# A change to a kernel

A Trainium2 kernel in raw Bass. Each change is traced through the code before it is run; then its result is given, and at the end why.

## The inputs

The reference program's inputs, by name, type and shape:

~~~text
L0_attn_x: float32 [8, 256, 256]
L0_attn_w_qkv: float32 [768, 256]
L0_attn_w_lr: float32 [6, 256]
L0_attn_w_o: float32 [256, 256]
L0_attn_w0: float32 [2, 128, 128]
L0_attn_w1: float32 [2, 128, 128]
L0_attn_w2: float32 [2, 128, 128]
L0_attn_o_norm_w: float32 [128]
L0_ffn_gate_w: float32 [16, 256]
L0_ffn_w13: float32 [16, 352, 256]
L0_ffn_w2: float32 [16, 256, 176]
L0_ffn_sw13: float32 [704, 256]
L0_ffn_sw2: float32 [256, 352]
L0_c: float32 [8, 256]
L0_wmod: float32 [256, 1536]
~~~

## The kernel

This version passes the check below. Parts that the changes do not touch are left out, as marked.

~~~python
import math
import struct
from contextlib import ExitStack
import concourse.bass as bass
from concourse import mybir
F32 = mybir.dt.float32
F32R = mybir.dt.float32r
BF16 = mybir.dt.bfloat16
ALU = mybir.AluOpType
ACT = mybir.ActivationFunctionType
AX = mybir.AxisListType
P = 128
B, L, D = 8, 256, 256
T = B * L
NT = T // P
TPB = L // P
BLK = 512
NBLK = T // BLK
KC = D // P
NH, HD = 2, 128
QKV = 3 * D
NLR = 3 * NH
# ... lines 23 to 25 left out
E, I, TOPK = 16, 176, 6
# ... lines 27 to 29 left out
CPG = 5
# ... lines 31 to 44 left out
SA, CA, GA, SB_, CB, GB = range(6)
# ... lines 46 to 51 left out
def build(nc, x_d, c_d, wmod_d, qkvw_d, w02_d, w1_d, wnat_d, wo_d, onw_d, gate_d, ident_d, moew_d, comb_d, out_d):
    ctx = ExitStack()
    with ctx:
# ... lines 55 to 83 left out
        qk = at("qk", [P, 2 * NH, NT, P], F32, R_q)
        v = at("v", [P, NH, NT, P], F32, R_v)
        qT = at("qT", [P, NH, T], F32, R_qT)
# ... lines 87 to 111 left out
        (wmod2, garow, gaab, gasg), end = carve(R_wo, [
            ("wmod2", [P, KC, 4 * D], F32), ("garow", [B, D], F32), ("gaab", [B, D], F32), ("gasg", [B, D], F32)])
# ... lines 114 to 122 left out
        s_sb, hid, dhb, dgb, kl0, kl2, vl1 = ([tb[i], tb[7 + i]] for i in range(7))
# ... lines 124 to 141 left out
        (raw,), end = carve(R_tmp + 20480, [("raw", [P, 2, WCOLS], F32)])
        assert end <= R_wo
        ident = sb("ident", [P, P], F32)
# ... lines 145 to 147 left out
        woT = sb("woT", [P, NH, D], F32)
# ... lines 149 to 155 left out
        scT = sb("scT", [P, KC, B], F32)
        modc = sb("modc", [P, 6, KC, B], F32)
        gab = sb("gab", [P, KC, B], F32)
        gsg = sb("gsg", [P, KC, B], F32)
        onw = sb("onw", [P, 1], F32)
        eps = sb("eps", [P, 1], F32)
        zero = sb("zero", [P, 1], F32)
# ... lines 163 to 170 left out
        rn = sb("rn", [P, 2 * NH, NT], F32)
        lrz = sb("lrz", [P, NT, NLR], F32)
        lra = sb("lra", [P, NT, NLR], F32)
        lrs = sb("lrs", [P, NT, NLR], F32)
        lrq = sb("lrq", [P, NT, NLR], F32)
        lrp = sb("lrp", [P, NT, NLR], F32)
        lr = sb("lr", [P, NT, NLR], F32)
# ... lines 178 to 194 left out
        banks = [ctx.enter_context(nc.psum_tensor(f"ps{i}", [P, 2 * BLK], F32)) for i in range(4)]
        def bank(i):
            return banks[i // 2][:, (i % 2) * BLK:(i % 2 + 1) * BLK]
        S = {n: sem(n) for n in (
# ... lines 199 to 205 stand in the diff
            "f_ps", "f_sum", "f_norm", "f_b", "f_inv", "x_init", "x_init_p", "t0_ps", "t0_a", "t0_v", "t_ps", "t_sb", "a_ps", "a_sb", "b_ps", "b_sb", "x_ps", "x_sb",
            "w_ok", "wt_ps", "wt_sb", "wsq_ok", "rss_ok", "rsq_ok", "ws_pow", "ws_chain", "ws_pool", "w_scale", "w_scale_p",
            "gh_ps", "g_ok", "gh_ok", "o_ps", "o_ok", "osq_ok", "oss_ps", "oss_v", "rr_ok", "y_ps", "x1a", "x1_ok",
            "x1t_ps", "x1t_ok", "stat2", "agg2", "var2", "rs2_ok", "xn2_ok", "tr2_ps", "h2_ok", "hi_ok", "lo_ok",
            "lg_ps", "rt", "rt_sub", "rt_ex", "cmb_ok", "cmb_ps", "combT_ok", "st_comb", "ld_cw0", "ld_cw1", "ld_cw2",
            "w_hi", "w_prep", "e_up", "e_sg", "e_a", "e_p", "e_hi", "e_lo", "e_dn", "y_acc")}
# ... lines 212 to 220 left out
        def gate_ps(i):
            return up_bank(i)[:, :, 0, :]
        def hid_ps(i):
# ... lines 224 to 229 stand in the diff
            return bank(6 + m % 2).bitcast(BF16)[:, 0:BLK].rearrange("p (a d) -> p a d", d=P)
        FIRST_T = [4, 5, 2, 3, 4, 5, 6, 7, 6, 7, 6, 7]
        TURN_AT = {1: (6,), 2: (7, 8), 5: (9,), 8: (10,), 9: (11,)}
# ... lines 233 to 235 left out
        def first_xt_ps(g):
            return bank(FIRST_T[g]).bitcast(BF16)[:, 0:BLK].rearrange("p (a d) -> p a d", d=P)
        def frob_ps(b):
            return bank(1)[:, 0:6] if b in (B - 3, B - 2) else bank(7)[:, 3 * P:3 * P + 6]
        NU = NWG * NBLK * CPG
        def unit(n):
            wg, blk, c = n // (NBLK * CPG), n // CPG % NBLK, n % CPG
            return wg, blk, c, slice(blk * BLK, (blk + 1) * BLK)
        def is_shared(n):
            return unit(n)[0] * CPG + unit(n)[2] < SHARED
# ... lines 246 to 248 left out
        for n in routed:
            r0 = (unit(n)[0] * CPG + unit(n)[2] - SHARED) * P
# ... lines 251 to 261 left out
        def _(sp):
            sp.dma_start(cT[:, :, :], c_d).then_inc(S["ld_c"], 16)
            sp.dma_start(x[:, 0:2, :], x_d[:, 0:2, :]).then_inc(S["ld_x0"], 16)
            sp.dma_start(x[:, 2:4, :], x_d[:, 2:4, :]).then_inc(S["ld_xa"], 16)
            for c in range(KC):
                sp.dma_start(qkvw[:, c, :], qkvw_d[:, c, :]).then_inc(S[f"ld_qkv{c}"], 16)
            sp.dma_start(x[:, 4:8, :], x_d[:, 4:8, :]).then_inc(S["ld_xb"], 16)
            sp.dma_start(x[:, 8:, :], x_d[:, 8:, :]).then_inc(S["ld_xc"], 16)
            sp.dma_start(w02[:, :, :], w02_d).then_inc(S["ld_w"], 16)
            sp.dma_start(w1s[:, :, :], w1_d).then_inc(S["ld_w"], 16)
            sp.dma_start(gatew[:, :, :], gate_d).then_inc(S["ld_w"], 16)
            sp.dma_start(wnat[:, :, :], wnat_d).then_inc(S["ld_wn"], 16)
# ... lines 274 to 291 stand in the diff
                for half in range(2):
                    if n == half * (NBLK // 2) * CPG:
                        sp.wait_ge(S["ld_ga"], 16 * NH)
                        sp.wait_ge(S["combT_ok"], 2 * (half + 1))
                        cols = slice(half * T // 2, (half + 1) * T // 2)
                        sp.dma_start(comb_d[:, cols], combT[:, cols]).then_inc(S["st_comb"], 16)
                        sp.wait_ge(S["st_comb"], 16 * (half + 1))
                if n in turn:
                    k = turn[n]
                    if k >= 3:
                        sp.wait_ge(S["e_p"], routed[k - 3] + 1)
                    else:
                        sp.wait_ge(S["y_ps"], NT)
                    for e, p0, p1 in pieces[k]:
                        sp.dma_start(cw[p0:p1, k % 3, :], comb_d[e, tok].partition_broadcast(p1 - p0)).then_inc(S[f"ld_cw{k % 3}"], 16)
                step = n % (NBLK * CPG) - 4
                if step >= 0 and step % 2 == 0 and step // 2 < CPG and wg + 1 < NWG:
                    weights((wg + 1) * CPG + step // 2)
            for i in range(NBLK):
                for c in range(KC):
                    sp.wait_ge(S["y_acc"], 2 * KC * ((NWG - 1) * NBLK + i) + 2 * (c + 1))
                    sp.dma_start(out_d[:, c, i * BLK:(i + 1) * BLK], x1T[:, c, i * BLK:(i + 1) * BLK]).then_inc(S["st_out"], 16)
            sp.wait_ge(S["st_out"], 16 * NBLK * KC)
        @block.gpsimd
        def _(po):
# ... lines 317 to 321 left out
            def h1_low(b):
                po.wait_ge(S["h1_hi"], b + 1)
                if b >= 2:
                    po.wait_ge(S["qkv_ps"], TPB * (b - 1))
# ... lines 326 to 336 left out
            for blk in range(NBLK):
                tiles = slice(blk * 4, blk * 4 + 4)
                po.wait_ge(S["ss_ok"], 4 * (blk + 1))
                exps = half[:, 0:NH * 4].rearrange("p (a t) -> p a t", a=NH)
                po.tensor_tensor(qkn[:, NH:, tiles], ss[:, NH:, tiles], exps, ALU.pow).then_inc(S["nrm_k"], 1)
                po.tensor_tensor(qkn[:, 0:NH, tiles], ss[:, 0:NH, tiles], exps, ALU.pow).then_inc(S["nrm_q"], 1)
                po.wait_ge(S["nrm_ok"], 2 * (blk + 1))
                for t in range(blk * 4, blk * 4 + 4):
                    q_t = qk[:, 0:NH, t, :]
                    po.tensor_tensor(q_t, q_t, bc(rn[:, 0:NH, t:t + 1], P), ALU.mult).then_inc(S["sc_q"], 1)
# ... lines 347 to 351 left out
                if blk == NBLK - 2:
                    po.wait_ge(S["wn_ss"], 6)
                    po.tensor_tensor(wnorm[:, :], wss[:, :], half[:, 0:6], ALU.pow).then_inc(S["wn_ok"], 1)
            def frobenius(b, last):
# ... lines 356 to 359 left out
                po.tensor_scalar(fnb[:, m], fnb[:, m], 1e-7, None, ALU.add).then_inc(S["f_b"], 1)
            def x_init(b):
                m = slice(6 * b, 6 * b + 6)
                po.wait_ge(S["f_inv"], b + 1)
                po.tensor_tensor(X[:, m, :], X[:, m, :], bc(finv[:, m].rearrange("p (a o) -> p a o", o=1), P), ALU.mult).then_inc(S["x_init_p"], 1)
            def key_rates(b):
                i, t = b % 2, b * TPB
                if b >= 2:
                    po.wait_ge(S["dw_ps"], b - 1)
                for h in range(NH):
                    for dst, j in ((kl0, 0), (kl2, 2)):
                        out = dst[i][:, :, :].rearrange("p (t h) d -> p t h d", h=NH)[:, :, h, :]
                        po.tensor_tensor(out, qk[:, NH + h, t:t + TPB, :], bc(lr[:, t:t + TPB, 3 * h + j:3 * h + j + 1], P),
                                         ALU.mult).then_inc(S["b_kl"], 1)
# ... lines 374 to 376 left out
            def gate_of(dst, mag, sign, done, base):
                po.tensor_scalar(sign, dst, 0.0, 2.0, ALU.is_ge, ALU.mult).then_inc(done, 1)
                po.wait_ge(done, base + 1)
                po.tensor_scalar(sign, sign, -1.0, None, ALU.add).then_inc(done, 1)
                po.wait_ge(done, base + 2)
                po.tensor_tensor(mag, sign, dst, ALU.mult).then_inc(done, 1)
                po.wait_ge(done, base + 3)
                po.tensor_scalar(mag, mag, 0.25, None, ALU.max).then_inc(done, 1)
# ... lines 385 to 399 stand in the diff
                    frobenius(0, 1)
            frobenius(2, 3)
            frobenius(4, 5)
            x_init(4)
            x_init(5)
# ... lines 405 to 410 stand in the diff
                    if wg == 0:
                        po.wait_ge(S["x_init"], ON_POOL)
                        po.wait_ge(S["x_init_p"], B - ON_POOL)
                        po.wait_ge(S["dw_ps"], B)
                    elif wg == 1:
                        po.wait_ge(S["y_ps"], NT)
                        po.wait_ge(S["tr2_ps"], B)
                    else:
                        po.wait_ge(S["e_dn"], (wg - 1) * NBLK * CPG)
                po.wait_ge(S[f"ld_raw{j % 2}"], 16 * (j // 2 + 1))
                po.tensor_copy(whi[wg % 2][:, c, :], raw[:, j % 2, :]).then_inc(S["w_hi"], 1)
                po.wait_ge(S["w_hi"], j + 1)
                po.tensor_tensor(wlo[wg % 2][:, c, :], raw[:, j % 2, :], whi[wg % 2][:, c, :].bitcast(F32),
                                 ALU.subtract).then_inc(S["w_prep"], 1)
            for j in range(CPG):
# ... lines 426 to 428 left out
            for b in range(B):
                po.tensor_tensor(wog[:, b, :, :], wog[:, b, :, :], woT[:, :, :], ALU.mult).then_inc(S["wog_ok"], 1)
# ... lines 431 to 434 left out
            for g in range(NGRP):
# ... lines 436 to 439 left out
                po.tensor_tensor(wv, wv, X[:, g * MPG:(g + 1) * MPG, :], ALU.add).then_inc(S["w_ok"], 1)
            def row_scales(b):
# ... lines 442 to 448 left out
                po.tensor_scalar(rowsi[:, m], rowsn[:, m], L2_EPS, None, ALU.add).then_inc(S["ws_pool"], 1)
# ... lines 450 to 452 left out
                po.tensor_tensor(wsc[:, b, :], rowsn[:, m], wnorm[:, :], ALU.mult).then_inc(S["w_scale_p"], 1)
            row_roots(1)
            for b in range(B):
# ... lines 456 to 459 left out
                elif b + 3 < B:
# ... lines 461 to 466 left out
            for j in range(CPG, CH):
                split_weights(j)
        @block.scalar
        def _(ac):
            ac.dma_start(wmod[:, :, :], wmod_d[:, :, 0:2 * D]).then_inc(S["ld_mod"], 16)
            ac.dma_start(ident[:, :], ident_d).then_inc(S["ld_id"], 16)
            ac.wait_ge(S["const"], 3)
            ac.wait_ge(S["ld_c"], 16)
            ac.activation(scT[:, :, :], cT[:, :, :], ACT.Silu, bias=zero[:, :]).then_inc(S["silu_c"], 1)
            def h1_out(b):
# ... lines 477 to 479 left out
                for c in range(KC):
                    ac.activation(h1T[:, b % 2, c, :], bank(b % 2)[:, c * L:(c + 1) * L], ACT.Identity,
                                  scale=modc[:, CA, c, b:b + 1], bias=modc[:, SA, c, b:b + 1]).then_inc(S["h1_ok"], 1)
                ac.wait_ge(S["h1_ok"], KC * (b + 1))
                if b >= 2:
                    ac.wait_ge(S["qkv_ps"], TPB * (b - 1))
                ac.activation(h1hi[:, b % 2, :, :], h1T[:, b % 2, :, :], ACT.Copy).then_inc(S["h1_hi"], 1)
            def turned_out(blk, kind):
                for h in range(NH):
# ... lines 489 to 495 stand in the diff
                if b >= 2:
# ... lines 497 to 509 stand in the diff
                if t == 0:
                    ac.wait_ge(S["ld_id"], 16)
                    ac.activation(identb[:, :], ident[:, :], ACT.Copy).then_inc(S["ident_ok"], 1)
                    for k in range(NS_STEPS):
                        ac.activation(aI[:, k, :], ident[:, :], ACT.Copy, scale=NS[k][0]).then_inc(S["ident_ok"], 1)
                if t < NT:
                    ac.wait_ge(S["qkv_ps"], t + 1)
                    ac.activation(qk[:, :, t, :], bank(4 + t % 2).rearrange("p (a d) -> p a d", d=P), ACT.Silu,
                                  bias=zero[:, :]).then_inc(S["qk_sb"], 1)
# ... lines 519 to 539 stand in the diff
                        ac.wait_ge(S["ld_wn"], 48)
# ... lines 541 to 551 stand in the diff
            def first_turned(g):
                ac.wait_ge(S["t0_ps"], g + 1)
                ac.activation(XT[:, g * MPG:(g + 1) * MPG, :], first_xt_ps(g), ACT.Copy).then_inc(S["t0_a"], 1)
            def grads_out(b):
                for h in range(NH):
                    m = b * 6 + h * 3
                    if h == 0:
                        ac.wait_ge(S["dw_ps"], b + 1)
                    ac.activation(dw[:, m:m + 3, :], bank(6 + h)[:, 0:3 * P].rearrange("p (a d) -> p a d", d=P),
                                  ACT.Copy).then_inc(S["dw_sb"], 1)
            def grad_squares(b, part=range(6)):
                ac.wait_ge(S["xb_ok"], b + 1)
                for m in [b * 6 + k for k in part]:
                    if m:
# ... lines 566 to 580 stand in the diff
                    grads_out(b - 1)
                if b >= 3:
                    sum_out(b - 3)
# ... lines 584 to 592 left out
            def row_squares(b):
# ... lines 594 to 596 left out
                ac.activation(wsq[b % 2][:, :, :], dw[:, 6 * b:6 * b + 6, :], ACT.Square, bias=zero[:, :]).then_inc(S["wsq_ok"], 1)
            for r in range(NGRP * NS_STEPS + 2):
# ... lines 599 to 601 left out
                if n < NGRP * NS_STEPS:
# ... lines 603 to 605 left out
                    ac.activation(Ar[:, n % 2, :], bank(n % 2), ACT.Copy, scale=NS[n // NGRP][1]).then_inc(S["a_sb"], 1)
# ... lines 607 to 610 left out
                if n >= 0:
                    g = n % NGRP
                    ac.wait_ge(S["x_ps"], n + 1)
                    ac.activation(X[:, g * MPG:(g + 1) * MPG, :], bank(4 + n % 2).rearrange("p (a d) -> p a d", d=P),
                                  ACT.Copy).then_inc(S["x_sb"], 1)
                if r == NGRP * NS_STEPS - 5:
                    row_squares(0)
                if r == NGRP * NS_STEPS - 1:
                    ac.activation(warm[:, :], zero[:, :], ACT.Silu, bias=zero[:, :])
            row_squares(1)
            def exponentials(half):
                tiles = slice(half * (NT // 2), (half + 1) * (NT // 2))
                ac.wait_ge(S["rt_sub"], half + 1)
                ac.activation(ex[:, tiles, :], ex[:, tiles, :], ACT.Exp, bias=zero[:, :]).then_inc(S["rt_ex"], 1)
            def combine_out(half):
                ac.wait_ge(S["cmb_ps"], half + 1)
                for i in range(2):
                    blk = 2 * half + i
                    ac.activation(combT[:, blk * BLK:(blk + 1) * BLK], comb_ps(half, i), ACT.Copy).then_inc(S["combT_ok"], 1)
            def gate_out(b):
# ... lines 631 to 634 left out
                for h in range(NH):
                    ac.activation(g_sb[:, b % 2, h, :], bank(2)[:, h * L:(h + 1) * L], ACT.Silu,
                                  scale=wsc[:, b, 3 * h:3 * h + 1], bias=zero[:, :]).then_inc(S["g_ok"], 1)
            def summed_squares(b):
                ac.wait_ge(S["w_ok"], (6 * b + 5) // MPG + 1)
                for m in range(6 * b, 6 * b + 6):
                    if m > 6 * WIDE:
                        ac.wait_ge(S["rsq_ok"], m - 6 * WIDE)
                    ac.activation(junk[:, :], dw[:, m, :], ACT.Square, bias=zero[:, :], accum_out=rows[:, m:m + 1]).then_inc(S["rsq_ok"], 1)
# ... lines 644 to 646 left out
            for s in range(B + 1):
                if s >= 1:
                    ac.wait_ge(S["x1t_ps"], s)
                    ac.activation(x1T[:, :, (s - 1) * L:s * L], bank(6).rearrange("p (c t) -> p c t", c=KC), ACT.Copy).then_inc(S["x1t_ok"], 1)
                if s < B:
# ... lines 652 to 655 left out
                    ac.activation(osq[:, b % 2, :, :], oT[:, b % 2, :, :], ACT.Square, bias=zero[:, :]).then_inc(S["osq_ok"], 1)
# ... lines 657 to 663 left out
                if b >= 0:
                    tok = slice(b * L, (b + 1) * L)
                    ac.wait_ge(S["mod2_ok"], 6)
                    ac.wait_ge(S["tr2_ps"], b + 1)
                    for c in range(KC):
                        ac.activation(h2T[:, c, tok], bank(1)[:, c * L:(c + 1) * L], ACT.Identity,
                                      scale=modc[:, CB, c, b:b + 1], bias=modc[:, SB_, c, b:b + 1]).then_inc(S["h2_ok"], 1)
                    ac.wait_ge(S["h2_ok"], KC * (b + 1))
                    ac.wait_ge(S["rsq_ok"], 6 * (min(B, b + 6) - WIDE))
                    ac.activation(h2hi[:, :, tok], h2T[:, :, tok], ACT.Copy).then_inc(S["hi_ok"], 1)
            def high(n):
# ... lines 675 to 677 left out
                ac.activation(ahi[:, n % 4, :], pm[:, n % 3, :], ACT.Copy).then_inc(S["e_hi"], 1)
            for n in range(NU):
# ... lines 680 to 686 left out
                ac.activation(sgm[:, n % 2, :], gate_bank(n), ACT.Silu, bias=zero[:, :]).then_inc(S["e_sg"], 1)
# ... lines 688 to 691 left out
        def _(pe_):
            mm = pe_.matmul
            def modulation(js, out, w, j0):
                for j in js:
                    for c in range(KC):
                        for kc in range(KC):
                            last = mm(out[:, (j * KC + c) * B:(j * KC + c + 1) * B],
                                      w[:, kc, (j - j0) * D + c * P:(j - j0) * D + (c + 1) * P], scT[:, kc, :], start=(kc == 0), stop=(kc == KC - 1))
                last.then_inc(S["mod_ps"], 1)
            def spin(count):
                for _ in range(count):
                    mm(bank(7)[:, 0:P], ones[:, :], ones[:, :], start=True, stop=True)
            def xn_turned(b):
# ... lines 705 to 707 left out
                for c in range(KC):
                    for tl in range(TPB):
                        last = pe_.transpose(bank(b % 2)[:, c * L + tl * P:c * L + (tl + 1) * P], xn[:, (b * TPB + tl) % 4, c * P:(c + 1) * P], ident[:, :])
                last.then_inc(S["tr_ps"], 1)
# ... lines 712 to 731 stand in the diff
                pe_.wait_ge(S["at_sb_a"], 2 * NH * (b * TPB // 4 + 1))
                if b == 0:
                    pe_.wait_ge(S["h1_ok"], KC * B)
# ... lines 735 to 742 stand in the diff
                    for h in range(NH):
                        tok = (b * TPB + tl) * P
                        mm(up_bank(i)[:, tl * NH + h, :, :], kT[:, h, tok:tok + P],
                           w02[:, h, :].rearrange("p (g d) -> p g d", g=2), start=True, stop=True)
                        last = mm(dh_ps(i)[:, tl * NH + h, :], vT[:, h, tok:tok + P], w1s[:, h, :], start=True, stop=True)
                last.then_inc(S["up_ps"], 1)
            pe_.wait_ge(S["const"], 3)
            spin(11)
            pe_.wait_ge(S["silu_c"], 1)
            pe_.wait_ge(S["ld_mod"], 16)
# ... lines 753 to 759 stand in the diff
                if t == 0:
                    spin(4)
                if t < NT:
                    if t >= 2:
                        pe_.wait_ge(S["v_sb"], 2 * (t - 1))
                    b, tl = divmod(t, TPB)
                    tok = slice(tl * P, (tl + 1) * P)
                    pe_.wait_ge(S["h1_hi"], b + 1)
                    for k, (h_, w_) in enumerate(((h1hi, qkvhi), (h1lo, qkvhi), (h1hi, qkvlo))):
                        if k == 1:
                            pe_.wait_ge(S["h1_lo"], b + 1)
                        for c in range(KC):
                            if t == 0 and k != 1:
                                pe_.wait_ge(S["qw_hi" if k == 0 else "qw_lo"], c + 1)
# ... lines 774 to 793 stand in the diff
                else:
                    pe_.wait_ge(S["f_s7"], 1)
                mm(frob_ps(b), ones[:, :], fss[:, 6 * b:6 * b + 6], start=True, stop=True).then_inc(S["f_ps"], 1)
# ... lines 797 to 810 stand in the diff
                        for tl in range(TPB):
                            last = mm(bank(6 + h)[:, j * P:(j + 1) * P], left[i][:, tl * NH + h, :], right[i][:, tl * NH + h, :],
                                      start=(tl == 0), stop=(tl == TPB - 1))
                last.then_inc(S["dw_ps"], 1)
            def first_turn(g):
# ... lines 816 to 826 left out
                elif g >= 9:
                    pe_.wait_ge(S["t_sb"], {9: 2, 10: 5, 11: 6}[g])
                for a in range(MPG):
                    last = pe_.transpose(first_xt_ps(g)[:, a, :], X[:, g * MPG + a, :], identb[:, :])
# ... lines 831 to 837 stand in the diff
                    if b >= 4:
                        pe_.wait_ge(S["f_sum"], b - 3)
# ... lines 840 to 849 left out
            def weights_turned(g):
# ... lines 851 to 855 left out
                for a in range(MPG):
                    last = pe_.transpose(bank(6 + g % 2)[:, a * P:(a + 1) * P], dw[:, g * MPG + a, :], ident[:, :])
                last.then_inc(S["wt_ps"], 1)
            for r in range(NR + 2):
                n = r
                if n < NR:
# ... lines 862 to 868 left out
                    elif n == 1:
                        pe_.wait_ge(S["f_sum"], B - 1)
                    for a in range(MPG):
                        XTm = XT[:, g * MPG + a, :]
                        last = mm(bank(n % 2)[:, a * P:(a + 1) * P], XTm, XTm, start=True, stop=True)
                    last.then_inc(S["a_ps"], 1)
                n = r - 1
                if 0 <= n < NR:
# ... lines 877 to 881 left out
                    for a in range(MPG):
                        Am = Ar[:, n % 2, a * P:(a + 1) * P]
                        last = mm(bank(2 + n % 2)[:, a * P:(a + 1) * P], Am, Am, start=True, stop=True)
# ... lines 885 to 939 left out
            def up(n):
                wg, blk, c, tok = unit(n)
                if blk == 0:
                    pe_.wait_ge(S["w_prep"], wg * CPG + c + 1)
                if wg == 0 and c == 0:
                    pe_.wait_ge(S["lo_ok"], BLK // L * (blk + 1))
# ... lines 946 to 1016 left out
            def down(n):
# ... lines 1018 to 1021 left out
                for f in range(KC):
                    if c == 0 and n:
                        pe_.wait_ge(S["y_acc"], 2 * KC * (n // CPG - 1) + 2 * (f + 1))
                    cols = slice(KC * 2 * P + f * P, KC * 2 * P + (f + 1) * P)
                    hi, lo = whi[wg % 2][:, c, cols], wlo[wg % 2][:, c, cols]
                    for k, (w_, a_) in enumerate(((hi, ahi[:, n % 4, :]), (lo, ahi[:, n % 4, :]), (hi, alo[:, n % 3, :]))):
                        last = mm(bank(6 + f), w_, a_, start=(c == 0 and k == 0), stop=(c == CPG - 1 and k == 2))
                last.then_inc(S["e_dn"], 1)
            def combine_turned(half):
# ... lines 1031 to 1034 left out
                for i in range(2):
                    for a in range(4):
                        last = pe_.transpose(comb_ps(half, i)[:, a * P:(a + 1) * P], cmb[:, half * (NT // 2) + 4 * i + a, :], ident[:, :])
# ... lines 1038 to 1049 left out
        def _(ve):
            ve.memset(zero[:, :], 0.0).then_inc(S["const"], 1)
# ... lines 1052 to 1056 left out
            def stats(k):
# ... lines 1058 to 1064 left out
                ve.tensor_scalar(var2[:, t0:t1], mv[:, t0:t1, 1], LN_EPS, None, ALU.add).then_inc(S["var1"], 1)
            def normalise(b):
# ... lines 1067 to 1069 left out
                for t in range(b * TPB, (b + 1) * TPB):
                    ve.tensor_scalar(xn[:, t % 4, :], x[:, t, :], mv[:, t, 0:1], rstd[:, t:t + 1], ALU.subtract, ALU.mult).then_inc(S["xn_ok"], 1)
            def q_out(blk):
                for h in range(NH):
                    n = blk * 6 + 2 * NH + h
                    ve.wait_ge(S["at_ps"], n + 1)
                    ve.tensor_copy(qT[:, h, blk * BLK:(blk + 1) * BLK], bank(2 + n % 2)).then_inc(S["at_sb_v"], 1)
            def scale_k(blk):
                tiles = slice(blk * 4, blk * 4 + 4)
                for i, (part, ready) in enumerate(((slice(NH, 2 * NH), "nrm_k"), (slice(0, NH), "nrm_q"))):
                    n = 2 * blk + i + 1
                    ve.wait_ge(S[ready], blk + 1)
# ... lines 1082 to 1088 stand in the diff
                            ve.tensor_tensor(k_t, k_t, bc(rn[:, NH:2 * NH, t:t + 1], P), ALU.mult).then_inc(S["sc_k"], 1)
            ve.wait_ge(S["ld_x0"], 16)
            stats(0)
# ... lines 1092 to 1102 left out
            for t in range(NT):
# ... lines 1104 to 1106 left out
                ve.wait_ge(S["qk_sb"], t + 1)
                if t >= 2:
                    ve.wait_ge(S["ss_ok"], t - 1)
                ve.tensor_tensor(sq[:, t % 2, :].rearrange("p (a d) -> p a d", d=P), qk[:, :, t, :], qk[:, :, t, :], ALU.mult).then_inc(S["sq_ok"], 1)
                ve.wait_ge(S["sq_ok"], t + 1)
                ve.tensor_reduce(ss[:, :, t], sq[:, t % 2, :].rearrange("p (a d) -> p a d", d=P), AX.X, ALU.add).then_inc(S["ss_ok"], 1)
                if t == 2:
                    stats(4)
                if i == 0 and blk >= 2:
# ... lines 1116 to 1122 stand in the diff
                    ve.wait_ge(S["dw_ps"], b - 1)
                if b >= 1:
                    ve.wait_ge(S["b_dg"], b)
# ... lines 1126 to 1140 stand in the diff
                nonlocal n_c
# ... lines 1142 to 1157 stand in the diff
            def norm_inverse(b):
                m = slice(6 * b, 6 * b + 6)
                ve.wait_ge(S["f_b"], root_of(b))
                ve.reciprocal(finv[:, m], fnb[:, m]).then_inc(S["f_inv"], 1)
            def x_init(b):
# ... lines 1163 to 1165 left out
                ve.tensor_tensor(X[:, m, :], X[:, m, :], bc(finv[:, m].rearrange("p (a o) -> p a o", o=1), P), ALU.mult).then_inc(S["x_init"], 1)
            def first_turned(g):
                ve.wait_ge(S["t0_ps"], g + 1)
                ve.tensor_copy(XT[:, g * MPG:(g + 1) * MPG, :], first_xt_ps(g)).then_inc(S["t0_v"], 1)
# ... lines 1170 to 1176 stand in the diff
                ve.tensor_tensor(dgb[i][:, :, :], dgb[i][:, :, :], dh_ps(i), ALU.mult).then_inc(S["b_dg"], 1)
                if b >= 1:
                    cast_grads(b - 1)
# ... lines 1180 to 1188 left out
            ve.tensor_tensor(gsq[:, :, :], X[:, 6 * (B - 1):, :], X[:, 6 * (B - 1):, :], ALU.mult).then_inc(S["g_sq"], 1)
# ... lines 1190 to 1197 left out
            def row_sums(b):
                ve.wait_ge(S["wsq_ok"], b + 1)
                ve.tensor_reduce(rows[:, 6 * b:6 * b + 6], wsq[b % 2][:, :, :], AX.X, ALU.add).then_inc(S["rss_ok"], 1)
            def row_scales(b):
                m = slice(6 * b, 6 * b + 6)
                ve.wait_ge(S["ws_pow"], b + 1)
                wstep(ve.tensor_scalar(rowsi[:, m], rowsn[:, m], L2_EPS, None, ALU.add))
                wstep(ve.reciprocal(rowsn[:, m], rowsi[:, m]))
                ve.wait_ge(S["wn_ok"], 1)
                ve.tensor_tensor(wsc[:, b, :], rowsn[:, m], wnorm[:, :], ALU.mult).then_inc(S["w_scale"], 1)
# ... lines 1208 to 1210 left out
            for r in range(NR + 1):
# ... lines 1212 to 1217 left out
                if 0 <= n < NR:
# ... lines 1219 to 1222 left out
                    ve.scalar_tensor_tensor(out=Br[:, n % 2, :], in0=bank(2 + n % 2), scalar=c_ / (b_ * b_), in1=Ar[:, n % 2, :],
                                            op0=ALU.mult, op1=ALU.add).then_inc(S["b_sb"], 1)
                if r == 1:
                    ve.wait_ge(S["g_sq"], 1)
                    ve.tensor_reduce(fss[:, 6 * (B - 1):], gsq[:, :, :], AX.X, ALU.add).then_inc(S["f_s7"], 1)
# ... lines 1228 to 1270 left out
            def route_combine(half):
# ... lines 1272 to 1276 left out
                ve.tensor_tensor(cmb[:, tiles, :], cmb[:, tiles, :], col(mx, tiles), ALU.mult).then_inc(S["cmb_ok"], 1)
# ... lines 1278 to 1281 left out
            def gate_hidden(b):
# ... lines 1283 to 1285 left out
                for h in range(NH):
                    ve.wait_ge(S["g_ok"], NH * b + h + 1)
                    ve.scalar_tensor_tensor(out=gh[:, b % 2, h, :], in0=bank(3)[:, h * L:(h + 1) * L], scalar=wsc[:, b, 3 * h + 2:3 * h + 3],
                                            in1=g_sb[:, b % 2, h, :], op0=ALU.mult, op1=ALU.mult).then_inc(S["gh_ok"], 1)
# ... lines 1290 to 1295 left out
            for s in range(B + 1):
                b = s
                if b < B:
# ... lines 1299 to 1302 left out
                    for h in range(NH):
                        ve.tensor_scalar(oT[:, b % 2, h, :], bank(4)[:, h * L:(h + 1) * L], wsc[:, b, 3 * h + 1:3 * h + 2],
                                         None, ALU.mult).then_inc(S["o_ok"], 1)
# ... lines 1306 to 1309 left out
                if b >= 0:
                    ve.wait_ge(S["rs2_ok"], b + 1)
                    ve.wait_ge(S["x1t_ps"], b + 1)
                    for t in range(b * TPB, (b + 1) * TPB):
                        ve.tensor_scalar(x[:, t, :], x[:, t, :], mv[:, t, 0:1], rstd[:, t:t + 1], ALU.subtract, ALU.mult).then_inc(S["xn2_ok"], 1)
# ... lines 1315 to 1317 left out
                if b < B:
# ... lines 1319 to 1322 left out
                    ve.tensor_scalar(oss[:, cols], bank(7)[:, cols], 1.0 / HD, LN_EPS, ALU.mult, ALU.add).then_inc(S["oss_v"], 1)
# ... lines 1324 to 1327 left out
                if b < B:
                    ve.wait_ge(S["rr_ok"], b + 1)
                    tiles = range(b * TPB, (b + 1) * TPB)
                    for h, done in enumerate(("x1a", "x1_ok")):
                        for t in tiles:
                            ve.wait_ge(S["y_ps"] if h == 0 else S["x1a"], t + 1)
                            ve.scalar_tensor_tensor(out=x[:, t, :], in0=bank(5 * (t % TPB))[:, h * D:(h + 1) * D], scalar=rr[:, t * NH + h:t * NH + h + 1],
                                                    in1=x[:, t, :], op0=ALU.mult, op1=ALU.add).then_inc(S[done], 1)
# ... lines 1336 to 1431 left out
~~~

## The check

Each version is built for the chip and then run in the instruction-level simulator with its race detector on. The run must end, and the outputs must be finite and agree with the reference within bounds. A version can fail by a data race, a semaphore race, a deadlock, NaN or inf, wrong values, a read of memory that it has not written, or a refusal by the build. The simulator fills memory that was never written with NaN and refuses most reads of bytes that still belong to an earlier tile. The race detector takes semaphore waits and drains, with what follows from them, as order. Queue order serves between TensorE's matmuls and transposes, except in the row-tile case below; on another engine it does not order a compute instruction's write after an earlier compute instruction's read, whatever the distance. It also counts as data races, when nothing orders them, two engines on one PSUM bank and 32-partition quadrant, reads included; two matmuls from different row tiles of one tiling mode into one bank and quadrant; and two Pool instructions in which different Q7 cores both read or both write the same 16 partitions, the cores being counted from each operand's start partition. A wait on an engine's compute instruction covers its earlier compute instructions. Most reads of SBUF or PSUM bytes last written under another tensor's name are refused, padding included.

## Change 1, to the kernel above

~~~diff
--- before.py
+++ after.py
@@ -199,7 +199,7 @@
             "ld_x0", "ld_xa", "ld_xb", "ld_xc", "ld_mod", "ld_mod2", "ld_id", "ld_qkv0", "ld_qkv1", "ld_c", "ld_wn", "ld_w", "ld_raw0", "ld_raw1", "st_out",
             "const", "ident_ok", "silu_c", "mod_ps", "mod_sb", "mod_ok", "mod2_sb", "mod2_ok", "ga_ps", "ga_sb", "ga_ok", "wo_ok", "st_ga", "ld_ga", "wog_ok", "wn_ss", "wn_ok",
             "stat1", "agg1", "var1", "rs_ok", "xn_ok", "tr_ps", "h1_ok", "h1_hi", "h1_lo", "qw_hi", "qw_lo",
-            "qkv_ps", "qk_sb", "v_sb", "sq_ok", "ss_ok", "nrm_k", "nrm_q", "nrm_e", "nrm_ok", "sc_k", "sc_q", "at_ps", "at_sb_a", "at_sb_v",
+            "qkv_ps", "qk_sb", "v_sb", "sq_ok", "ss_ok", "nrm_k", "nrm_q", "nrm_e", "nrm_ok", "sc_k", "sc_l", "sc_q", "at_ps", "at_sb_a", "at_sb_v", "at_sb_q",
             "lr_z", "lr_e", "lr_c", "lr_ok",
             "up_ps", "sig", "b_sg", "b_u", "b_ds", "b_dhb", "b_hid", "b_t", "b_dg", "b_kl", "b_vl", "dw_ps", "dw_sb",
             "xb_ok", "f_ss", "g_sq", "f_s7",
@@ -224,6 +224,8 @@
             return up_bank(i)[:, :, 1, :]
         def up_bank(i):
             return banks[i][:, :].rearrange("p (m g d) -> p m g d", m=4, g=2)
+        def turn_ps(n):
+            return bank((2 if n < 6 * (NBLK - 1) or n in (6 * (NBLK - 1) + NH, 6 * (NBLK - 1) + NH + 1) else 6) + n % NH)
         def dh_ps(i):
             return bank(4 + i).rearrange("p (m d) -> p m d", d=P)
         def xt_ps(m):
@@ -274,18 +276,20 @@
             sp.dma_start(woT[:, :, :], wo_d).then_inc(S["ld_wn"], 16)
             sp.dma_start(onw[:, :], onw_d).then_inc(S["ld_wn"], 16)
             sp.dma_start(wmod2[:, :, :], wmod_d[:, :, 2 * D:]).then_inc(S["ld_mod2"], 16)
+            sp.wait_ge(S["dw_ps"], B)
+            def weights(j):
+                if j >= 2:
+                    sp.wait_ge(S["w_prep"], j - 1)
+                sp.dma_start(raw[:, j % 2, :], moew_d[:, j, :]).then_inc(S[f"ld_raw{j % 2}"], 16)
+            weights(0)
+            weights(1)
             gate_rows = comb_d[0]
             sp.wait_ge(S["ga_ok"], 5)
             sp.dma_start(gate_rows.rearrange("(b d) -> b d", d=D), garow[:, :]).then_inc(S["st_ga"], 16)
             sp.wait_ge(S["st_ga"], 16)
             for h in range(NH):
                 sp.dma_start(wog[:, :, h, :], gate_rows.partition_broadcast(P).rearrange("p (b d) -> p b d", d=D)).then_inc(S["ld_ga"], 16)
-            sp.wait_ge(S["dw_ps"], B)
-            def weights(j):
-                if j >= 2:
-                    sp.wait_ge(S["w_prep"], j - 1)
-                sp.dma_start(raw[:, j % 2, :], moew_d[:, j, :]).then_inc(S[f"ld_raw{j % 2}"], 16)
-            for j in range(CPG):
+            for j in range(2, CPG):
                 weights(j)
             for n in range(NU):
                 wg, blk, c, tok = unit(n)
@@ -385,15 +389,12 @@
                 po.wait_ge(done, base + 4)
                 po.tensor_tensor(dst, sign, mag, ALU.mult).then_inc(done, 1)
             gate_slope(0)
-            po.wait_ge(S["mod2_sb"], 1)
-            po.tensor_scalar(modc[:, CB, :, :], modc[:, CB, :, :], 1.0, None, ALU.add).then_inc(S["mod2_ok"], 1)
-            gate_of(modc[:, GB, :, :], gab[:, :, :], gsg[:, :, :], S["mod2_ok"], 1)
-            po.wait_ge(S["ga_sb"], 1)
-            gate_of(garow[:, :], gaab[:, :], gasg[:, :], S["ga_ok"], 0)
             po.wait_ge(S["lr_ok"], 1)
-            po.wait_ge(S["sc_k"], NT)
+            po.wait_ge(S["sc_k"], NT - 4)
             key_rates(0)
             for b in range(1, B):
+                if b == (NBLK - 1) * 4 // TPB:
+                    po.wait_ge(S["sc_l"], 4 * NH)
                 key_rates(b)
                 gate_slope(b)
                 if b == 5:
@@ -405,6 +406,11 @@
             for b in (6, 7):
                 frobenius(b, b)
                 x_init(b)
+            po.wait_ge(S["mod2_sb"], 1)
+            po.tensor_scalar(modc[:, CB, :, :], modc[:, CB, :, :], 1.0, None, ALU.add).then_inc(S["mod2_ok"], 1)
+            gate_of(modc[:, GB, :, :], gab[:, :, :], gsg[:, :, :], S["mod2_ok"], 1)
+            po.wait_ge(S["ga_sb"], 1)
+            gate_of(garow[:, :], gaab[:, :], gasg[:, :], S["ga_ok"], 0)
             def split_weights(j):
                 wg, c = divmod(j, CPG)
                 if c == 0:
@@ -489,7 +495,23 @@
                     n = blk * 6 + kind * NH + h
                     ac.wait_ge(S["at_ps"], n + 1)
                     dst = (vT, kT)[kind]
-                    ac.activation(dst[:, h, blk * BLK:(blk + 1) * BLK], bank(2 + n % 2), ACT.Copy).then_inc(S["at_sb_a"], 1)
+                    ac.activation(dst[:, h, blk * BLK:(blk + 1) * BLK], turn_ps(n), ACT.Copy).then_inc(S["at_sb_a"], 1)
+            def turned_q(blk):
+                for h in range(NH):
+                    n = blk * 6 + 2 * NH + h
+                    ac.wait_ge(S["at_ps"], n + 1)
+                    ac.activation(qT[:, h, blk * BLK:(blk + 1) * BLK], turn_ps(n), ACT.Copy).then_inc(S["at_sb_q"], 1)
+            def last_keys():
+                ac.wait_ge(S["nrm_ok"], 2 * (NBLK - 1) + 1)
+                for t in range(NT - 4, NT):
+                    for h in range(NH):
+                        k_t = qk[:, NH + h, t, :]
+                        ac.activation(k_t, k_t, ACT.Copy, scale=rn[:, NH + h, t:t + 1]).then_inc(S["sc_l"], 1)
+            def scaled_values(b):
+                for t in range(b * TPB, (b + 1) * TPB):
+                    for h in range(NH):
+                        ac.activation(vl1[b % 2][:, (t - b * TPB) * NH + h, :], v[:, h, t, :], ACT.Copy,
+                                      scale=lr[:, t, 3 * h + 1:3 * h + 2]).then_inc(S["b_vl"], 1)
             def sigmoid(b):
                 i = b % 2
                 ac.wait_ge(S["up_ps"], b + 1)
@@ -497,13 +519,13 @@
                     ac.wait_ge(S["b_ds"], b - 1)
                 ac.activation(s_sb[i][:, :, :], gate_ps(i), ACT.Sigmoid, bias=zero[:, :]).then_inc(S["sig"], 1)
             psum_mod = bank(3)[:, 0:2 * KC * B].rearrange("p (j c b) -> p j c b", j=2, c=KC)
-            psum_mod2 = bank(7)[:, SB_ * KC * B:(GB + 1) * KC * B].rearrange("p (j c b) -> p j c b", j=3, c=KC)
+            psum_mod2 = bank(5)[:, SB_ * KC * B:(GB + 1) * KC * B].rearrange("p (j c b) -> p j c b", j=3, c=KC)
             ac.wait_ge(S["mod_ps"], 1)
             ac.activation(modc[:, SA, :, :], psum_mod[:, SA, :, :], ACT.Copy).then_inc(S["mod_ok"], 1)
             ac.activation(modc[:, CA, :, :], psum_mod[:, CA, :, :], ACT.Identity, bias=ones[:, 0:1]).then_inc(S["mod_ok"], 1)
             ac.wait_ge(S["mod_ok"], 2)
             h1_out(0)
-            for t in range(NT + 5):
+            for t in range(NT):
                 blk, i = divmod(t, 4)
                 if t % TPB == 0 and t // TPB + 1 < B:
                     h1_out(t // TPB + 1)
@@ -519,21 +541,10 @@
                     ac.activation(v[:, :, t, :], bank(6 + t % 2)[:, 0:NH * HD].rearrange("p (a d) -> p a d", d=P), ACT.Silu,
                                   bias=zero[:, :]).then_inc(S["v_sb"], 1)
                     ac.activation(lrz[:, t, :], bank(6 + t % 2)[:, NH * HD:NH * HD + NLR], ACT.Copy).then_inc(S["v_sb"], 1)
-                if t == NT + 2:
-                    ac.wait_ge(S["mod_ps"], 2)
-                    ac.activation(modc[:, SB_:GB + 1, :, :], psum_mod2, ACT.Copy).then_inc(S["mod2_sb"], 1)
                 if i in (2, 3) and blk >= 1:
                     turned_out(blk - 1, i - 2)
-                if t == NT + 3:
-                    ac.wait_ge(S["ga_ps"], 1)
-                    ac.activation(garow[:, :], bank(6)[0:B, 0:D], ACT.Copy).then_inc(S["ga_sb"], 1)
                 if t == 14:
                     ac.activation(woT[:, :, :], woT[:, :, :], ACT.Copy, scale=onw[:, 0:1]).then_inc(S["wo_ok"], 1)
-                if t == NT + 4:
-                    for h in range(NH):
-                        n = (NBLK - 1) * 6 + 2 * NH + h
-                        ac.wait_ge(S["at_ps"], n + 1)
-                        ac.activation(qT[:, h, (NBLK - 1) * BLK:], bank(2 + n % 2), ACT.Copy).then_inc(S["at_sb_v"], 1)
                 if 8 <= t < 14:
                     m = t - 8
                     if m == 0:
@@ -541,11 +552,20 @@
                     else:
                         ac.wait_ge(S["wn_ss"], m)
                     ac.activation(junk[:, :], wnat[:, m, :], ACT.Square, bias=zero[:, :], accum_out=wss[:, m:m + 1]).then_inc(S["wn_ss"], 1)
-                if t == NT:
-                    sigmoid(0)
-                    ac.wait_ge(S["lr_z"], 2)
-                    ac.activation(lra[:, :, :], lra[:, :, :], ACT.Exp, scale=-1.0, bias=zero[:, :]).then_inc(S["lr_e"], 1)
+            ac.wait_ge(S["lr_z"], 2)
+            ac.activation(lra[:, :, :], lra[:, :, :], ACT.Sigmoid, scale=-1.0, bias=zero[:, :]).then_inc(S["lr_e"], 1)
+            sigmoid(0)
+            turned_q(NBLK - 2)
+            turned_out(NBLK - 1, 0)
+            last_keys()
+            ac.wait_ge(S["mod_ps"], 2)
+            ac.activation(modc[:, SB_:GB + 1, :, :], psum_mod2, ACT.Copy).then_inc(S["mod2_sb"], 1)
+            ac.wait_ge(S["ga_ps"], 1)
+            ac.activation(garow[:, :], bank(5)[0:B, P:P + D], ACT.Copy).then_inc(S["ga_sb"], 1)
+            turned_out(NBLK - 1, 1)
+            turned_q(NBLK - 1)
             ac.wait_ge(S["lr_ok"], 1)
+            scaled_values(0)
             def sum_out(b):
                 ac.wait_ge(S["f_ps"], b + 1)
                 ac.activation(fsum[:, 6 * b:6 * b + 6], frob_ps(b), ACT.Copy).then_inc(S["f_sum"], 1)
@@ -566,15 +586,12 @@
                         ac.wait_ge(S["f_ss"], m)
                     ac.activation(junk[:, :], X[:, m, :], ACT.Square, bias=zero[:, :], accum_out=fss[:, m:m + 1]).then_inc(S["f_ss"], 1)
             for b in range(B):
-                i, t = b % 2, b * TPB
                 if b >= 1:
                     sigmoid(b)
                 if b >= 2:
                     ac.wait_ge(S["dw_ps"], b - 1)
-                for tl in range(TPB):
-                    for h in range(NH):
-                        ac.activation(vl1[i][:, tl * NH + h, :], v[:, h, t + tl, :], ACT.Copy,
-                                      scale=lr[:, t + tl, 3 * h + 1:3 * h + 2]).then_inc(S["b_vl"], 1)
+                if b >= 1:
+                    scaled_values(b)
                 if b >= 2:
                     grad_squares(b - 2, range(6) if b < B - 1 else range(3))
                 if b >= 1:
@@ -712,20 +729,26 @@
             def turned(blk, kind):
                 if kind == 0:
                     pe_.wait_ge(S["v_sb"], 2 * 4 * (blk + 1))
+                elif kind == 1 and blk == NBLK - 1:
+                    pe_.wait_ge(S["sc_l"], 4 * NH)
                 else:
                     pe_.wait_ge(S["sc_k"] if kind == 1 else S["sc_q"], 4 * (blk + 1))
                 for h in range(NH):
                     n = blk * 6 + kind * NH + h
                     if kind == 0 and blk == 0:
                         pe_.wait_ge(S["mod_ok"], 2)
-                    elif kind == 0:
+                    elif kind == 0 and blk < NBLK - 1:
                         pe_.wait_ge(S["at_sb_v"], NH * (blk - 1) + h + 1)
-                    else:
+                    elif kind == 1 and blk == NBLK - 1:
+                        pe_.wait_ge(S["at_sb_q"], h + 1)
+                    elif kind == 2 and blk == NBLK - 1:
+                        pe_.wait_ge(S["at_sb_a"], 2 * NH * blk + h + 1)
+                    elif kind:
                         pe_.wait_ge(S["at_sb_a"], 2 * NH * blk + NH * (kind - 1) + h + 1)
                     for i in range(4):
                         t = blk * 4 + i
                         src = v[:, h, t, :] if kind == 0 else qk[:, (NH if kind == 1 else 0) + h, t, :]
-                        last = pe_.transpose(bank(2 + n % 2)[:, i * P:(i + 1) * P], src, ident[:, :])
+                        last = pe_.transpose(turn_ps(n)[:, i * P:(i + 1) * P], src, ident[:, :])
                     last.then_inc(S["at_ps"], 1)
             def fast_up(b):
                 i = b % 2
@@ -735,8 +758,9 @@
                     pe_.wait_ge(S["qk_sb"], NT)
                     pe_.wait_ge(S["ld_w"], 48)
                 elif b == 1:
-                    pe_.wait_ge(S["at_sb_v"], NH * NBLK)
                     pe_.wait_ge(S["at_sb_a"], 2 * NH * NBLK)
+                    pe_.wait_ge(S["mod2_sb"], 1)
+                    pe_.wait_ge(S["ga_sb"], 1)
                 else:
                     pe_.wait_ge(S["b_dg"], b - 1)
                 for tl in range(TPB):
@@ -753,7 +777,7 @@
             modulation((SA, CA), bank(3), wmod, 0)
             pe_.wait_ge(S["ld_id"], 16)
             xn_turned(0)
-            for t in range(NT + 5):
+            for t in range(NT + 1):
                 blk, i = divmod(t, 4)
                 if t % TPB == 0 and t // TPB + 1 < B:
                     xn_turned(t // TPB + 1)
@@ -774,20 +798,21 @@
                             for o, n0, n1 in ((bank(4 + t % 2), 0, BLK), (bank(6 + t % 2), BLK, QKV + NLR)):
                                 last = mm(o[:, 0:n1 - n0], h_[:, b % 2, c, tok], w_[:, c, n0:n1], start=(c == 0 and k == 0), stop=(c == KC - 1 and k == 2))
                     last.then_inc(S["qkv_ps"], 1)
-                if t == NT + 1:
-                    pe_.wait_ge(S["ld_mod2"], 16)
-                    pe_.wait_ge(S["v_sb"], 2 * NT)
-                    modulation((SB_, CB, GB), bank(7), wmod2, GA)
                 if t == NT:
                     fast_up(0)
                 if i in (2, 3) and blk >= 1:
                     turned(blk - 1, i - 2)
-                if t == NT + 2:
-                    for kc in range(KC):
-                        last = mm(bank(6)[0:B, 0:D], scT[:, kc, :], wmod2[:, kc, 0:D], start=(kc == 0), stop=(kc == KC - 1))
-                    last.then_inc(S["ga_ps"], 1)
                 if i == 0 and blk >= 2:
                     turned(blk - 2, 2)
+            turned(NBLK - 1, 0)
+            pe_.wait_ge(S["ld_mod2"], 16)
+            modulation((SB_, CB, GB), bank(5), wmod2, GA)
+            for kc in range(KC):
+                last = mm(bank(5)[0:B, P:P + D], scT[:, kc, :], wmod2[:, kc, 0:D], start=(kc == 0), stop=(kc == KC - 1))
+            last.then_inc(S["ga_ps"], 1)
+            turned(NBLK - 1, 1)
+            turned(NBLK - 1, 2)
+            fast_up(1)
             def frob_sums(b):
                 if b < B - 1:
                     pe_.wait_ge(S["f_ss"], 6 * (b + 1))
@@ -797,14 +822,13 @@
             def grads(b):
                 i = b % 2
                 pe_.wait_ge(S["b_dg"], b + 1)
-                pe_.wait_ge(S["b_kl"], 4 * (b + 1))
                 pe_.wait_ge(S["b_vl"], 4 * (b + 1))
                 if b >= 1:
                     pe_.wait_ge(S["dw_sb"], NH * b)
                 else:
-                    pe_.wait_ge(S["mod2_sb"], 1)
-                    pe_.wait_ge(S["ga_sb"], 1)
+                    pe_.wait_ge(S["at_sb_q"], 2 * NH)
                 for h in range(NH):
+                    pe_.wait_ge(S["b_kl"], 4 * b + 2 * (h + 1))
                     if b == B - 1 and h == 1:
                         frob_sums(B - 3)
                     for j, (left, right) in enumerate(((dgb, kl0), (vl1, hid), (dhb, kl2))):
@@ -831,7 +855,7 @@
                 last.then_inc(S["t0_ps"], 1)
             pe_.wait_ge(S["ident_ok"], 1 + NS_STEPS)
             for b in range(1, B + 1):
-                if b < B:
+                if b < B and b > 1:
                     fast_up(b)
                 if b >= 3:
                     pe_.wait_ge(S["dw_sb"], NH * (b - 1))
@@ -1082,7 +1106,7 @@
                     ve.tensor_scalar(qkn[:, part, tiles], qkn[:, part, tiles], L2_EPS, None, ALU.add).then_inc(S["nrm_e"], 1)
                     ve.wait_ge(S["nrm_e"], n)
                     ve.reciprocal(rn[:, part, tiles], qkn[:, part, tiles]).then_inc(S["nrm_ok"], 1)
-                    if i == 0:
+                    if i == 0 and blk < NBLK - 1:
                         ve.wait_ge(S["nrm_ok"], n)
                         for t in range(blk * 4, blk * 4 + 4):
                             k_t = qk[:, NH:2 * NH, t, :]
@@ -1116,7 +1140,7 @@
                     q_out(blk - 2)
                 if i == 0 and blk >= 1:
                     scale_k(blk - 1)
-            def through_gate(b):
+            def gate_slopes(b):
                 i = b % 2
                 ve.wait_ge(S["sig"], b + 1)
                 if b >= 2:
@@ -1126,15 +1150,14 @@
                 ve.tensor_tensor(sg[:, :, :], s_sb[i][:, :, :], gate_ps(i), ALU.mult).then_inc(S["b_sg"], 1)
                 ve.wait_ge(S["b_sg"], b + 1)
                 ve.scalar_tensor_tensor(out=u[:, :, :], in0=s_sb[i][:, :, :], scalar=-1.0, in1=sg[:, :, :], op0=ALU.add, op1=ALU.mult).then_inc(S["b_u"], 1)
+            def gate_products(b):
+                i = b % 2
                 ve.tensor_tensor(hid[i][:, :, :], sg[:, :, :], hid_ps(i), ALU.mult).then_inc(S["b_hid"], 1)
                 ve.tensor_tensor(dhb[i][:, :, :], sg[:, :, :], dh_ps(i), ALU.mult).then_inc(S["b_dhb"], 1)
             ve.wait_ge(S["v_sb"], 2 * NT)
             ve.tensor_scalar(lrz[:, :, :], lrz[:, :, :], BASE_LR_INV, None, ALU.add).then_inc(S["lr_z"], 1)
             ve.wait_ge(S["lr_z"], 1)
             ve.scalar_tensor_tensor(out=lra[:, :, :], in0=lrz[:, :, :], scalar=-1.0, in1=lrz[:, :, :], op0=ALU.mult, op1=ALU.max).then_inc(S["lr_z"], 1)
-            scale_k(NBLK - 1)
-            q_out(NBLK - 2)
-            through_gate(0)
             ve.wait_ge(S["lr_e"], 1)
             n_c = 0
             def step(ins):
@@ -1142,16 +1165,19 @@
                 n_c += 1
                 ins.then_inc(S["lr_c"], 1)
                 ve.wait_ge(S["lr_c"], n_c)
-            step(ve.tensor_scalar(lrp[:, :, :], lra[:, :, :], 2.0, None, ALU.add))
+            step(ve.tensor_scalar(lrp[:, :, :], lra[:, :, :], -1.0, 2.0, ALU.mult, ALU.add))
             step(ve.reciprocal(lrp[:, :, :], lrp[:, :, :]))
             step(ve.tensor_tensor(lrs[:, :, :], lra[:, :, :], lrp[:, :, :], ALU.mult))
             step(ve.tensor_tensor(lrq[:, :, :], lrs[:, :, :], lrs[:, :, :], ALU.mult))
             step(ve.tensor_scalar(lrp[:, :, :], lrq[:, :, :], 1.0 / 15, None, ALU.mult))
+            scale_k(NBLK - 1)
+            gate_slopes(0)
             for k in (13, 11, 9, 7, 5, 3):
                 step(ve.scalar_tensor_tensor(out=lrp[:, :, :], in0=lrp[:, :, :], scalar=1.0 / k, in1=lrq[:, :, :], op0=ALU.add, op1=ALU.mult))
             step(ve.scalar_tensor_tensor(out=lrp[:, :, :], in0=lrp[:, :, :], scalar=1.0, in1=lrs[:, :, :], op0=ALU.add, op1=ALU.mult))
             step(ve.tensor_scalar(lrz[:, :, :], lrz[:, :, :], 0.0, None, ALU.max))
             ve.scalar_tensor_tensor(out=lr[:, :, :], in0=lrp[:, :, :], scalar=2.0, in1=lrz[:, :, :], op0=ALU.mult, op1=ALU.add).then_inc(S["lr_ok"], 1)
+            gate_products(0)
             def cast_grads(b):
                 ve.wait_ge(S["dw_sb"], NH * (b + 1))
                 ve.tensor_copy(X[:, b * 6:b * 6 + 6, :], dw[:, b * 6:b * 6 + 6, :]).then_inc(S["xb_ok"], 1)
@@ -1170,7 +1196,8 @@
             for b in range(B):
                 i = b % 2
                 if b >= 1:
-                    through_gate(b)
+                    gate_slopes(b)
+                    gate_products(b)
                 ve.wait_ge(S["b_ds"], b + 1)
                 ve.tensor_tensor(dgb[i][:, :, :], u[:, :, :], hid_ps(i), ALU.mult).then_inc(S["b_t"], 1)
                 ve.wait_ge(S["b_t"], b + 1)
~~~

### Trace

1. Hunks in order.
- Names: adds `sc_l` and `at_sb_q`.
- `turn_ps(n)`: picks bank 2/3 or 6/7 for the turns.
- SP: `dw_ps` wait and `weights(0)`, `weights(1)` move ahead of the `ga_ok` wait and the gate row DMAs.
- Pool: the `mod2` and `garow` gate work moves after the last `x_init`; `key_rates(0)` waits `sc_k` at NT-4, and `b == 6` waits `sc_l` at 8.
- ACT: `turned_q`, `last_keys`, `scaled_values` are new; `psum_mod2` moves from bank 7 to bank 5; the loop ends at NT and a straight tail follows; Exp becomes Sigmoid; the `garow` copy reads `bank(5)[0:B, P:P + D]`.
- PE: `turned` gets new waits; `fast_up(1)` waits `mod2_sb`, `ga_sb`; modulation and the gate row matmul both go to bank 5; `grads` waits `b_kl` per head and `at_sb_q` at 4.
- DVE: the last block's key scaling moves to ACT; `through_gate` splits; the lr series starts from sigmoid.

2. Turn banks. NBLK = 4, so 6*(NBLK-1) = 18. For n = 0..17 the bank is 2 + n%2. n = 18, 19 (last values) use 6, 7; n = 20, 21 (last keys) use 2, 3; n = 22, 23 (last queries) use 6, 7. ACT and PE use the same function; DVE's `q_out` uses `bank(2 + n % 2)` only for blocks 0 and 1, n = 4, 5, 10, 11, which matches.

3. Are banks 6/7 free for n = 18, 19? `turned(3, 0)` waits `v_sb` >= 2*4*4 = 32, which is both ACT reads of each of the 16 tiles. No further branch applies for kind 0, block 3, and none is needed. For n = 20, 21 the wait is `at_sb_q` >= h+1, the ACT reads of n = 16, 17 by `turned_q(2)` in the same banks. For n = 22, 23 it is `at_sb_a` >= 12+h+1 = 13, 14, the reads of n = 18, 19. The reuse of these four banks is ordered.

4. Learning rate arithmetic. The old series used s = e/(2+e) with e = exp(-|z|). With g = sigmoid(-|z|) = e/(1+e), 2-g = (2+e)/(1+e), so g/(2-g) = e/(2+e). The step `lra, -1.0, 2.0, ALU.mult, ALU.add` gives 2-g and the next two steps give the quotient. Same value, so the results do not change here.

5. Last keys. ACT `last_keys` waits `nrm_ok` >= 7, the reciprocal for the last block's keys (n = 2*3+0+1 = 7), then scales 4 tiles by 2 heads, giving `sc_l` = 8. PE's `turned(3, 1)` waits 8. Pool's b = 6 reads tiles 12, 13 after `sc_l` 8, and earlier batches read tiles below 12, covered by `sc_k` 12. The DVE square and sum reads of `qk` precede `ss_ok`, which Pool awaited before `nrm_k`, which DVE awaited before `nrm_ok`; the chain covers ACT's in-place write.

6. Deadlock at the join? ACT waits `lr_z` 2 after its loop; DVE gives it after `v_sb` 32. ACT gives `lr_e`, then `sigmoid(0)`, which needs `up_ps` 1 from PE at t = 16. DVE runs five steps, then `scale_k(3)` (Pool needs only `ss_ok` 16), then `gate_slopes(0)`, which needs `sig` 1. PE meanwhile does `turned(2, 2)` (`sc_q` 12, `at_sb_a` 11, 12, reached at ACT's t = 15), then `turned(3, 0)`, modulation, and stops at `sc_l`. ACT gets there through `turned_q(2)` (`at_ps` 18), `turned_out(3, 0)` (`at_ps` 20) and `last_keys`. ACT's next waits, `mod_ps` 2 and `ga_ps` 1, are met by PE before its `sc_l` wait or independently of it. No cycle appears in the printed lines.

7. Bank 5 entry. The bank was last written by the projection of t = 15 (bank 4 + 15%2) and read by ACT into `qk`. `fast_up(0)` waits `qk_sb` NT earlier on PE, so modulation may write it. The columns: j = 3..5, (j*KC+c)*B runs from 48 to 96; the gate row takes 128 to 384. The bytes do not meet, and each accumulation group closes before the next opens, so the `start` flags harm no sum.

8. Are ACT's read of the modulation and PE's gate row write ordered? PE runs `modulation((SB_, CB, GB), bank(5), wmod2, GA)`, whose single `last.then_inc(S["mod_ps"], 1)` after all j takes `mod_ps` from 1 to 2. PE then goes straight on to `last = mm(bank(5)[0:B, P:P + D], scT[:, kc, :], ...)` with no wait between. ACT, at `ac.wait_ge(S["mod_ps"], 2)`, may read `psum_mod2` over all 128 partitions of bank 5 as soon as the modulation has finished.

9. The gate row output covers partitions 0 to 7, quadrant 0, of bank 5, and ACT's read includes quadrant 0 of the same bank. The Trainium skill's PSUM page says that a TensorE write and a ScalarE read on one bank and quadrant collide even at disjoint columns. ACT waiting `ga_ps` first would order them, but it waits that only after the read; so would PE waiting `mod2_sb` before the gate row. PE's `mod2_sb` wait stands in `fast_up(1)`, after the gate row. Nothing else intervenes: before the change the two outputs were in banks 7 and 6. The access pair is unordered on every schedule, whatever the time that ACT spends in `last_keys`.

10. Later bank 5 use: `fast_up(1)` writes `dh_ps(1)` there after `mod2_sb` and `ga_sb`, so that is closed. `grads(0)` writes banks 6, 7 after `at_sb_q` 4, which covers n = 22, 23. `b_kl` counts: Pool emits two per head, so 4b+2(h+1) fits.

11. SP and Pool: Pool's gate work now follows the last `x_init` and precedes the weight split; SP's `weights(2)` onward needs `ga_ok` 5 and `w_prep`, both given by Pool in that order, so no cycle. Lines that may still wait `at_sb_v` are left out and are not guessed at.

12. Forecast: the arithmetic, turn banks and joins hold. The certain fault is the unordered pair on bank 5, quadrant 0: ACT's `psum_mod2` read against PE's gate row matmuls. The race detector should report a PSUM bank conflict as a data race.

Verdict before the run: it fails with a data race (chance of passing: 4 in 100).

### Result

The version failed with a data race.

~~~text
PsumBankConflict: PSUM bank conflict (core 0): Activation READ(ps2) and the earlier PE WRITE(ps2) both use PSUM bank 5, partitions 0-31, and nothing orders them: the earlier instruction is PE instruction #349 and engine Activation is only synchronized with PE instructions through #347.
Prior Instruction I-2856 :  PE Matmult out=[dt.float32@ps2_set+640:[[1024, 8], [1, 256]]] in=[dt.float32@wmod2_71_set+1024:[[2048, 128], [1, 256]], dt.float32@scT_130_set+8:[[16, 128], [1, 8]]] start_tensor_calc=False stop_tensor_calc=True tile_size=(128, 32) tile_position=(0, 0)  update:S[ga_ps]++1
Current Instruction I-1095 : ACT Activation wait:S[mod_ps]>=2 out=[dt.float32@modc_131_set+48:[[96, 128], [1, 48]]] in=[dt.float32@ps2_set+560:[[1024, 128], [1, 48]], 0, 1, 0] func=ActivationFunctionType.Copy  update:S[mod2_sb]++1
~~~

## Trying a fix

Steps 8 and 9 found it: I-1095 is the `psum_mod2` read, released by `mod_ps` 2 through PE #347; I-2856, PE #349, is the gate row's last matmul. ACT must wait `ga_ps` before that read; this keeps PE's stream unbroken.

~~~diff
--- before.py
+++ after.py
@@ -560,6 +560,6 @@
             last_keys()
             ac.wait_ge(S["mod_ps"], 2)
+            ac.wait_ge(S["ga_ps"], 1)
             ac.activation(modc[:, SB_:GB + 1, :, :], psum_mod2, ACT.Copy).then_inc(S["mod2_sb"], 1)
-            ac.wait_ge(S["ga_ps"], 1)
             ac.activation(garow[:, :], bank(5)[0:B, P:P + D], ACT.Copy).then_inc(S["ga_sb"], 1)
             turned_out(NBLK - 1, 1)
~~~

Both bank 5 reads on ACT now follow the last gate row matmul, and `fast_up(1)` still waits for both reads. PE reaches `ga_ps` without needing `mod2_sb`, so no cycle arises. The gate row's `start` clears written-bits, not the modulation's data. No count or space changes. What remains is a second fault that the first one hid, perhaps in left-out lines that overlay memory or wait on `at_sb_v`; the printed waits show none. Chance of passing: 83 in 100.

The patched version passed the check.

The pass confirms that waiting on `ga_ps` orders the reported pair, with no deadlock or hidden fault in the simulator; the patched version was not run on a chip. The patch cures the fault. It gives up only the start of the `modc` copy during the gate row matmuls. The merged bank and the rest of the change stay. The try's "ACT must wait `ga_ps`" is too strict: as step 9 noted, a PE wait on `mod2_sb` before the gate row would order the pair too.

## Why change 1 failed

The deciding rule, in the check's text and in the Trainium skill's PSUM page, goes by bank and 32-partition quadrant, not by bytes. Separate banks made the early copy safe before the change.

A chip can be harmed: by the same page, overlap raises `PSUM_COLLISION` and mostly gives the reader wrong data. No run shows whether the two would overlap in time.

The trace in hindsight. The trace's forecast was right; steps 8 and 9 decided it.

Step 4 is false in "the results do not change here": the two forms are equal in exact arithmetic only, since `Sigmoid` and `Exp` are separate table fits and the rounding differs. The patched version's pass shows its outputs within bounds.

Step 5 is false in "The DVE square and sum reads of `qk`": the multiply reads `qk`, while the `tensor_reduce` that sums reads `sq`. The ordering chain still holds.

Step 6 is false in "Pool needs only `ss_ok` 16": before that block Pool also waits `nrm_ok` 6 and, at block 2, `wn_ss` 6. Both come from earlier DVE and ACT work, so no cycle follows.

Steps 6 and 11 rest partly on left-out Pool and DVE lines. The patched version, which differs from the failing one only in the moved wait, passed with the turn banks, rates and joins in place. No run tested those hunks alone.

To carry over. When outputs from separate PSUM banks are merged into one bank, check that each read is ordered, before or after, against every matmul into that bank and quadrant, not just after the one that made its own columns.
